# DLRM pairwise bilinear feature interaction followed by a three-layer MLP

A Trainium2 kernel in raw Bass, and a series of changes to it. Each change is traced through the code, then its result is given.

The batch runs in two halves of 512, and each half walks 16 steps over field pairs; step `g` has `g % FP + 1` groups, 272 groups in all. GPSIMD gathers embedding rows, the tensor engine transposes them into `xT`, and the scalar and vector engines split them and, with GPSIMD, the weights into high and low parts for the `project` matmuls. The vector engine multiplies each result in the three-slot ring `left` by `X`, and `reduce` sums the products into `z_sum`, which `copy_z` moves to `z` in chunks of 64 units; three MLP layers follow, the first of which reads `z`. Every engine but SP, which walks `loads`, walks the same list from `make_plan`, and counting semaphores order them, so a wait is safe when the work that feeds it stands earlier in that list.

## The inputs

The reference program's inputs, by name, type and shape:

~~~text
dense_ctx: float32 [1024, 16]
ids: int32 [1024, 32]
tbl_0: float32 [1000, 64]
tbl_1: float32 [1000, 64]
tbl_2: float32 [12500, 64]
tbl_3: float32 [1250, 64]
tbl_4: float32 [125000, 64]
tbl_5: float32 [125000, 64]
tbl_6: float32 [1000, 64]
tbl_7: float32 [1250, 64]
tbl_8: float32 [125000, 64]
tbl_9: float32 [1000, 64]
tbl_10: float32 [12500, 64]
tbl_11: float32 [12500, 64]
tbl_12: float32 [1000, 64]
tbl_13: float32 [1250, 64]
tbl_14: float32 [1250, 64]
tbl_15: float32 [1250, 64]
tbl_16: float32 [12500, 64]
tbl_17: float32 [12500, 64]
tbl_18: float32 [1250, 64]
tbl_19: float32 [1000, 64]
tbl_20: float32 [1250, 64]
tbl_21: float32 [12500, 64]
tbl_22: float32 [12500, 64]
tbl_23: float32 [1000, 64]
tbl_24: float32 [1250, 64]
tbl_25: float32 [1250, 64]
tbl_26: float32 [12500, 64]
tbl_27: float32 [1000, 64]
tbl_28: float32 [1000, 64]
tbl_29: float32 [1000, 64]
tbl_30: float32 [1000, 64]
tbl_31: float32 [1000, 64]
W_top1: float32 [512, 512]
b_top1: float32 [512]
W_top2: float32 [512, 256]
b_top2: float32 [256]
W_top3: float32 [256, 1]
L0_rec_W: float32 [496, 64, 64]
~~~

## The kernel

This version passes the check below.

~~~python
from contextlib import ExitStack
import numpy as np
import concourse.bass as bass
from concourse import mybir
ALU = mybir.AluOpType
ACT = mybir.ActivationFunctionType
F32 = mybir.dt.float32
F32R = mybir.dt.float32r
P = 128
B = 1024
F = 32
D = 64
FP = F // 2
HB = 512
HALVES = B // HB
BT = HB // P
NPAIR = F * (F - 1) // 2
NCTX = 16
STEPS = FP * HALVES
UNITS = 2 * NPAIR // 4 + FP // 2
CHUNK = 64
CHUNKS = UNITS // CHUNK
H1, H2 = 512, 256
MLP_BANKS = H1 // P + H2 // P + 1
RING = 3
REDUCE_LAG = 2
REDUCE_BATCH = 3
PRODS = REDUCE_LAG + REDUCE_BATCH
RAW = 2
WSLOTS = 4
GATHERS = 4
X_RING = 4
X_SLOTS = 20
RESIDENT = 6
PIECE = 8
SHARED = (13, 7)
FREE = (13, 9)
DVE_PIECES = 1
X_LATEST = 11
X_AHEAD = 6
X_APART = 2
LO_AFTER = (1, 3)
ROWS_AFTER = 2
ROWS_AT_ONCE = FP + 4
MLP_STEPS = (1, 2, 3)
def first_pair(i):
    return sum(F - 1 - a for a in range(i))
def step_of(g):
    return g // FP, FP - 1 - g % FP
def resident(g):
    return g % FP < RESIDENT
def fields_to_split(g):
    h, m = step_of(g)
    return [i for i in (2 * m + 1, 2 * m) if i < F - 1 and not (h and resident(g))]
def pool_splits(piece):
    g, i, a, n = piece
    h, s = divmod(g, FP)
    return s >= FREE[h] or (s >= SHARED[h] and a >= DVE_PIECES * PIECE)
def pieces_of_field(i):
    pairs = F - 1 - i
    return [(a, min(PIECE, pairs - a)) for a in range(0, pairs, PIECE)]
def groups_of_step(m):
    return [m] + list(range(FP - 1, m, -1))
def row_fields():
    rows = []
    for g in range(FP):
        m = step_of(g)[1]
        for k in groups_of_step(m):
            if k == m:
                rows.append((NPAIR + m, first_pair(2 * m)))
            else:
                for i in (2 * m, 2 * m + 1):
                    a = first_pair(i) + 2 * k - i - 1
                    rows.append((a, a + 1))
    return rows
def z_row(u):
    return 32 * (u % 4) + 2 * (u % CHUNK // 4)
def w1_rows():
    index = np.zeros((P, CHUNKS), np.int32)
    for u, (a, b) in enumerate(row_fields()):
        index[z_row(u), u // CHUNK] = a
        index[z_row(u) + 1, u // CHUNK] = b
    return index
def make_plan():
    groups, pieces, prepare = [], [], []
    units = 0
    for g in range(STEPS):
        for k in groups_of_step(step_of(g)[1]):
            groups.append((g, k, units))
            units += 1 if k == step_of(g)[1] else 2
        mine = []
        for i in fields_to_split(g):
            for a, n in pieces_of_field(i):
                mine.append(("split_w", len(pieces)))
                pieces.append((g, i, a, n))
        prepare.append((mine, [("transpose", g), ("split_x", (g, 0)), ("split_x", (g, 1))]))
    first = [next(G for G, x in enumerate(groups) if x[0] == g) for g in range(STEPS)] + [len(groups)]
    before = [[] for _ in groups]
    rows = [(odd, t) for odd in (0, 1) for t in range(BT)]
    for g in range(STEPS):
        w, x = prepare[g]
        if g == 0:
            before[0] += [("gather", (a, *row)) for a in range(GATHERS + 1) for row in rows] + w + x
            continue
        begin, end = first[g - 1], first[g]
        if g > FP // 2:
            end -= 2
        if g <= FP:
            rows_at = min(end, begin + 1)
            at = max(rows_at, end - X_LATEST)
        else:
            at = rows_at = min(end, max(first[g - X_RING + 1], end - X_AHEAD, at + X_APART))
        for n, piece in enumerate(w):
            before[begin + n * (end - begin) // len(w)].append(piece)
        before[at] += x[:1]
        if g + GATHERS < STEPS:
            for n, row in enumerate(rows):
                spot = rows_at + (ROWS_AFTER + n if g + GATHERS > ROWS_AT_ONCE else 0)
                before[spot].append(("gather", (g + GATHERS, *row)))
            if g + GATHERS == FP:
                before[rows_at].append(("gather_w1", 0))
        for late, split in zip(LO_AFTER, x[1:]):
            before[min(end, at + late)].append(split)
    plan, done, diagonal = [("context", h) for h in range(HALVES)], 0, -1
    def reduce_up_to(n):
        nonlocal done
        while done < n:
            plan.append(("reduce", done))
            done += 1
    for G, (g, k, u) in enumerate(groups):
        h, m = step_of(g)
        if k == m:
            reduce_up_to(diagonal + 1)
            diagonal = G
            if h and g % FP in MLP_STEPS:
                reduce_up_to(first[FP])
                n = MLP_STEPS.index(g % FP) + 1
                plan += [("layer1_early", 0)] * (n == 1) + [(f"layer{n}", 0)]
        plan += before[G]
        plan.append(("project", G))
        if G + 1 - done >= REDUCE_LAG + REDUCE_BATCH:
            reduce_up_to(done + REDUCE_BATCH)
    plan.append(("layer1_early", HALVES - 1))
    reduce_up_to(len(groups))
    plan += [(f"layer{n}", HALVES - 1) for n in (1, 2, 3)]
    return plan, groups, pieces
def dlrm_tower(nc, dense_ctx, ids, tables, W, W1, b1, W2, b2, W3, w1_index, out):
    plan, groups, pieces = make_plan()
    last_of_chunk = {}
    for G, (g, k, u) in enumerate(groups):
        n = 1 if k == step_of(g)[1] else 2
        for x in range(u, u + n):
            if x % CHUNK == CHUNK - 1:
                last_of_chunk[G] = x // CHUNK
    ctx = ExitStack()
    with ctx:
        def sb(name, shape, dt=F32):
            return ctx.enter_context(nc.sbuf_tensor(name, shape, dt))
        def sem(name):
            return ctx.enter_context(nc.semaphore(name))
        ids_sb = sb("ids_sb", [P, HALVES * BT, F], mybir.dt.int32)
        w1_index_sb = sb("w1_index_sb", [P, CHUNKS], mybir.dt.int32)
        context_rows = sb("context_rows", [P, HALVES * BT, NCTX])
        gathered = sb("gathered", [P, GATHERS, BT, 2, D])
        raw_w = sb("raw_w", [D, RAW, F - 1, D])
        w_split = sb("w_split", [P, WSLOTS, F, D], F32R)
        w_resident = sb("w_resident", [P, 2 * RESIDENT ** 2, D], F32R)
        x_hi = sb("x_hi", [P, X_RING, 2, HB], F32R)
        x_lo = sb("x_lo", [P, X_RING, 2, HB], F32R)
        X = sb("X", [P, X_SLOTS, HB])
        products = sb("products", [P, PRODS, 2, HB])
        diagonal = sb("diagonal", [P, HALVES, HB])
        ident = sb("ident", [P, P])
        ones_window = sb("ones_window", [P, 62])
        diag_window = sb("diag_window", [P, FP, 62])
        z = sb("z", [P, CHUNKS, HB])
        h1 = sb("h1", [P, H1 // P, HB])
        h2 = sb("h2", [P, H2 // P, HB])
        w1_sb = sb("w1_sb", [P, CHUNKS, H1])
        w2_sb = sb("w2_sb", [P, H1 // P, H2])
        w3_sb = sb("w3_sb", [P, H2 // P])
        b1_sb = sb("b1_sb", [P, H1 // P])
        b2_sb = sb("b2_sb", [P, H2 // P])
        y = h1[0:1, 0, :]
        left = ctx.enter_context(nc.psum_tensor("left", [P, RING, 2, HB], F32))
        xT = ctx.enter_context(nc.psum_tensor("xT", [P, HB], F32))
        z_sum = ctx.enter_context(nc.psum_tensor("z_sum", [P, HB], F32))
        ids_loaded = sem("ids_loaded")
        index_loaded = sem("index_loaded")
        context_loaded = sem("context_loaded")
        w1_loaded = sem("w1_loaded")
        mlp_loaded = sem("mlp_loaded")
        raw_loaded = [sem(f"raw_loaded{r}") for r in range(RAW)]
        rows_gathered = [sem(f"rows_gathered{r}") for r in range(GATHERS)]
        constants_zeroed = sem("constants_zeroed")
        ident_ready = sem("ident_ready")
        windows_ready = sem("windows_ready")
        diagonal_zeroed = sem("diagonal_zeroed")
        split_zeroed = sem("split_zeroed")
        transposed = sem("transposed")
        context_placed = sem("context_placed")
        x_hi_natural = sem("x_hi_natural")
        x_copied = sem("x_copied")
        x_lo_natural = sem("x_lo_natural")
        x_hi_doubled = sem("x_hi_doubled")
        x_lo_doubled = sem("x_lo_doubled")
        w_hi_ready = sem("w_hi_ready")
        w_lo_by_dve = sem("w_lo_by_dve")
        w_lo_by_pool = sem("w_lo_by_pool")
        projected = sem("projected")
        multiplied = sem("multiplied")
        reduced = sem("reduced")
        z_copied = sem("z_copied")
        layer_summed = sem("layer_summed")
        layer_copied = sem("layer_copied")
        y_stored = sem("y_stored")
        slot, freed, use, mlp_banks = {}, [], 0, 0
        for what, n in plan:
            if what == "project":
                slot[what, n] = use
                freed.append((multiplied, n + 1))
                use += 1
            elif what in ("layer1_early", "layer2", "layer3"):
                for piece in range(2 if what == "layer1_early" else 1):
                    slot[what.removesuffix("_early"), n, piece] = use
                    mlp_banks += 1 if what == "layer3" else 2
                    freed.append((layer_copied, mlp_banks))
                    use += 1
        def claim(eng, n):
            if n >= RING:
                eng.wait_ge(*freed[n - RING])
            return n % RING
        def groups_through(g):
            return sum(1 for x in groups if x[0] <= g)
        diag_group = [next(G for G, x in enumerate(groups) if x[0] == g) for g in range(STEPS)]
        last_use = {}
        for G, (g, k, u) in enumerate(groups):
            last_use[step_of(g)[0], k] = G
        def units_through(G):
            g, k, u = groups[G]
            return u + (1 if k == step_of(g)[1] else 2)
        loads = [(g, i) for g in range(STEPS) for i in fields_to_split(g)]
        last_piece = {x[:2]: n for n, x in enumerate(pieces)}
        def weights(g, i, part, cell, n):
            s = g % FP
            if resident(g):
                at = 2 * (s * s + (s + 1) * (i % 2)) + cell
                return w_resident[part, at:at + n, :]
            return w_split[part, i % WSLOTS, cell:cell + n, :]
        def wait_w_lo(eng, n):
            by_pool = sum(pool_splits(x) for x in pieces[:n + 1])
            by_dve = n + 1 - by_pool
            if by_pool:
                eng.wait_ge(w_lo_by_pool, by_pool)
            if by_dve:
                eng.wait_ge(w_lo_by_dve, by_dve)
        def x_slot(h, k):
            return (FP * h + FP - 1 - k) % X_SLOTS
        block = ctx.enter_context(nc.Block())
        def split_w_lo(eng, n, made):
            g, i, a, pairs = pieces[n]
            load = loads.index((g, i))
            eng.wait_ge(w_hi_ready, n + 1)
            cell = a + 1 - i % 2
            eng.tensor_tensor(weights(g, i, slice(D, P), cell, pairs), raw_w[:, load % RAW, a:a + pairs, :],
                              weights(g, i, slice(0, D), cell, pairs).bitcast(F32), ALU.subtract).then_inc(made, 1)
        @block.sync
        def _(sp):
            sp.dma_start(ids_sb[:, :, :], ids.rearrange("(t p) f -> p t f", p=P)).then_inc(ids_loaded, 16)
            sp.dma_start(context_rows[:, :, :], dense_ctx.rearrange("(t p) f -> p t f", p=P)).then_inc(context_loaded, 16)
            sp.dma_start(w1_index_sb[:, :], w1_index).then_inc(index_loaded, 16)
            for n, (g, i) in enumerate(loads):
                if n >= RAW:
                    wait_w_lo(sp, last_piece[loads[n - RAW]])
                a, pairs = first_pair(i), F - 1 - i
                sp.dma_start(raw_w[:, n % RAW, 0:pairs, :],
                             W[a:a + pairs].rearrange("p d e -> d p e")).then_inc(raw_loaded[n % RAW], 16)
                if n == 6:
                    sp.dma_start(w2_sb[:, :, :], W2.rearrange("(c p) n -> p c n", p=P)).then_inc(mlp_loaded, 16)
                    with nc.allow_non_contiguous_dma(reason="a few hundred words"):
                        sp.dma_start(w3_sb[:, :], W3.rearrange("(c p) n -> p (c n)", p=P)).then_inc(mlp_loaded, 16)
                        sp.dma_start(b1_sb[:, :], b1.rearrange("(c p) -> p c", p=P)).then_inc(mlp_loaded, 16)
                        sp.dma_start(b2_sb[:, :], b2.rearrange("(c p) -> p c", p=P)).then_inc(mlp_loaded, 16)
            for h in range(HALVES):
                sp.wait_ge(layer_copied, MLP_BANKS * (h + 1))
                sp.dma_start(out[h * HB:(h + 1) * HB, :].rearrange("b o -> o b"), y).then_inc(y_stored, 16)
            sp.wait_ge(y_stored, 16 * HALVES)
        @block.gpsimd
        def _(pool):
            nc.gpsimd.memset(ident[:, :], 0.0).then_inc(constants_zeroed, 1)
            nc.gpsimd.memset(ones_window[:, :], 0.0).then_inc(constants_zeroed, 1)
            nc.gpsimd.memset(diag_window[:, :, :], 0.0).then_inc(constants_zeroed, 1)
            pool.wait_ge(constants_zeroed, 3)
            nc.gpsimd.affine_select(out=ident[:, :], in_=ident[:, :], compare_op=ALU.not_equal, fill=1.0, base=0,
                                    pattern=[[-1, P]], channel_multiplier=1).then_inc(ident_ready, 1)
            pool.wait_ge(ids_loaded, 16)
            def gather(g, odd, t):
                h, m = step_of(g)
                f = 2 * m + odd
                if g >= GATHERS and (odd, t) == (0, 0):
                    pool.wait_ge(transposed, HALVES + g - GATHERS + 1)
                pool.indirect_dma_start(
                    out=gathered[:, g % GATHERS, t, odd, :], out_offset=None, in_=tables[f],
                    in_offset=bass.IndirectOffsetOnAxis(ap=ids_sb[:, h * BT + t, f:f + 1], axis=0),
                ).then_inc(rows_gathered[g % GATHERS], 16)
            def gather_w1():
                pool.wait_ge(index_loaded, 16)
                for c in range(CHUNKS):
                    pool.indirect_dma_start(
                        out=w1_sb[:, c, :], out_offset=None, in_=W1,
                        in_offset=bass.IndirectOffsetOnAxis(ap=w1_index_sb[:, c:c + 1], axis=0),
                    ).then_inc(w1_loaded, 16)
            for what, n in plan:
                if what == "gather":
                    gather(*n)
                elif what == "gather_w1":
                    gather_w1()
                elif what == "split_w" and pool_splits(pieces[n]):
                    split_w_lo(pool, n, w_lo_by_pool)
        @block.vector
        def _(dve):
            nc.vector.memset(diagonal[:, :, :], 0.0).then_inc(diagonal_zeroed, 1)
            nc.vector.memset(w_split[:, 0:WSLOTS:2, 0, :].bitcast(F32), 0.0).then_inc(split_zeroed, 1)
            for g in range(RESIDENT):
                nc.vector.memset(weights(g, 2 * step_of(g)[1], slice(0, P), 0, 1).bitcast(F32), 0.0).then_inc(split_zeroed, 1)
            dve.wait_ge(constants_zeroed, 3)
            nc.vector.memset(ones_window[0:D, 30:31], 1.0).then_inc(windows_ready, 1)
            nc.vector.memset(ones_window[D:P, 31:32], 1.0).then_inc(windows_ready, 1)
            nc.vector.memset(diag_window[D:P, :, 31:32], 1.0).then_inc(windows_ready, 1)
            dve.wait_ge(ident_ready, 1)
            nc.vector.tensor_copy(diag_window[0:NCTX, :, 30], ident[0:NCTX, 0:FP]).then_inc(windows_ready, 1)
            def split_x(g, odd):
                dve.wait_ge(x_hi_natural, 2 * (g + 1))
                dve.wait_ge(x_copied, g + 1)
                h, m = step_of(g)
                if g >= X_RING:
                    dve.wait_ge(projected, groups_through(g - X_RING))
                at = slice(D * odd, D * odd + D)
                nc.vector.tensor_tensor(x_lo[at, g % X_RING, odd, :], X[at, x_slot(h, m), :],
                                        x_hi[at, g % X_RING, odd, :].bitcast(F32), ALU.subtract).then_inc(x_lo_natural, 1)
            def multiply(G):
                g, k, u = groups[G]
                h, m = step_of(g)
                s = slot["project", G] % RING
                dve.wait_ge(projected, G + 1)
                if k == m:
                    if g % FP == 0:
                        dve.wait_ge(context_placed, h + 1)
                    else:
                        dve.wait_ge(reduced, units_through(diag_group[g - 1]))
                    nc.vector.tensor_tensor(diagonal[D:P, h, :], left[D:P, s, 0, :], X[D:P, x_slot(h, k), :],
                                            ALU.mult).then_inc(multiplied, 1)
                    return
                if G >= PRODS:
                    dve.wait_ge(reduced, units_through(G - PRODS))
                nc.vector.tensor_tensor(products[:, G % PRODS, :, :], left[:, s, :, :],
                                        X[:, x_slot(h, k):x_slot(h, k) + 1, :].to_broadcast([P, 2, HB]), ALU.mult).then_inc(multiplied, 1)
            for what, n in plan:
                if what == "split_x":
                    split_x(*n)
                elif what == "split_w" and not pool_splits(pieces[n]):
                    split_w_lo(dve, n, w_lo_by_dve)
                elif what == "project":
                    multiply(n)
        @block.scalar
        def _(act):
            def place_context(h):
                act.wait_ge(transposed, h + 1)
                act.wait_ge(diagonal_zeroed, 1)
                nc.scalar.activation(diagonal[0:NCTX, h, :], xT[0:NCTX, :], ACT.Copy).then_inc(context_placed, 1)
            def read_transposed(g):
                h, m = step_of(g)
                act.wait_ge(transposed, HALVES + g + 1)
                if g >= X_RING:
                    act.wait_ge(projected, groups_through(g - X_RING))
                for odd in (0, 1):
                    at = slice(D * odd, D * odd + D)
                    nc.scalar.activation(x_hi[at, g % X_RING, odd, :], xT[at, :], ACT.Copy).then_inc(x_hi_natural, 1)
                if g >= X_SLOTS:
                    act.wait_ge(multiplied, last_use[step_of(g - X_SLOTS)] + 1)
                nc.scalar.activation(X[:, x_slot(h, m), :], xT[:, :], ACT.Copy).then_inc(x_copied, 1)
                for odd in (0, 1):
                    at, other = slice(D * odd, D * odd + D), slice(D - D * odd, P - D * odd)
                    nc.scalar.activation(x_hi[other, g % X_RING, odd, :], xT[at, :], ACT.Copy).then_inc(x_hi_doubled, 1)
            def double_lo(g, odd):
                act.wait_ge(x_lo_natural, 2 * g + odd + 1)
                at, other = slice(D * odd, D * odd + D), slice(D - D * odd, P - D * odd)
                nc.scalar.activation(x_lo[other, g % X_RING, odd, :], x_lo[at, g % X_RING, odd, :].bitcast(F32),
                                     ACT.Copy).then_inc(x_lo_doubled, 1)
            def round_w(n):
                g, i, a, pairs = pieces[n]
                load = loads.index((g, i))
                act.wait_ge(raw_loaded[load % RAW], 16 * (load // RAW + 1))
                if g >= 2:
                    act.wait_ge(projected, groups_through(g - 2))
                nc.scalar.activation(weights(g, i, slice(0, D), a + 1 - i % 2, pairs),
                                     raw_w[:, load % RAW, a:a + pairs, :], ACT.Copy).then_inc(w_hi_ready, 1)
            def copy_z(G):
                c = last_of_chunk[G]
                act.wait_ge(reduced, CHUNK * (c + 1))
                if c >= CHUNKS:
                    act.wait_ge(layer_summed, MLP_BANKS * (c // CHUNKS - 1) + H1 // P)
                nc.scalar.activation(z[:, c % CHUNKS, :], z_sum[:, :], ACT.Copy).then_inc(z_copied, 1)
            def relu(what, h, piece):
                s = slot[what, h, piece] % RING
                n = MLP_BANKS * h + {"layer1": 0, "layer2": H1 // P}[what] + 2 * piece
                act.wait_ge(mlp_loaded, 64)
                if what == "layer1" and h:
                    act.wait_ge(y_stored, 16 * h)
                for j in (0, 1):
                    c = 2 * piece + j
                    to, bias = (h1, b1_sb) if what == "layer1" else (h2, b2_sb)
                    act.wait_ge(layer_summed, n + j + 1)
                    nc.scalar.activation(to[:, c, :], left[:, s, j, :], ACT.Relu,
                                         bias=bias[:, c:c + 1]).then_inc(layer_copied, 1)
            for what, n in plan:
                if what == "context":
                    place_context(n)
                elif what == "transpose":
                    read_transposed(n)
                elif what == "split_x":
                    double_lo(*n)
                elif what == "split_w":
                    round_w(n)
                elif what == "reduce" and n in last_of_chunk:
                    copy_z(n)
                elif what in ("layer1", "layer2"):
                    for piece in range(2 if what == "layer1" else 1):
                        relu(what, n, piece)
                elif what == "layer3":
                    act.wait_ge(layer_summed, MLP_BANKS * (n + 1))
                    nc.scalar.activation(y, left[0:1, slot[what, n, 0] % RING, 0, :],
                                         ACT.Copy).then_inc(layer_copied, 1)
        @block.tensor
        def _(pe):
            def transpose_context(h):
                if h == 0:
                    pe.wait_ge(ident_ready, 1)
                    pe.wait_ge(context_loaded, 16)
                else:
                    pe.wait_ge(context_placed, h)
                for t in range(BT):
                    ins = nc.tensor.transpose(xT[0:NCTX, t * P:(t + 1) * P], context_rows[:, h * BT + t, :], ident[:, :])
                ins.then_inc(transposed, 1)
            def transpose_x(g):
                pe.wait_ge(rows_gathered[g % GATHERS], 16 * 2 * BT * (g // GATHERS + 1))
                if g == 0:
                    pe.wait_ge(context_placed, HALVES)
                else:
                    pe.wait_ge(x_hi_doubled, 2 * g)
                for t in range(BT):
                    ins = nc.tensor.transpose(xT[:, t * P:(t + 1) * P],
                                              gathered[:, g % GATHERS, t, :, :].rearrange("p a d -> p (a d)"), ident[:, :])
                ins.then_inc(transposed, 1)
            def project(G):
                g, k, u = groups[G]
                m = step_of(g)[1]
                if k == m:
                    pe.wait_ge(x_hi_doubled, 2 * (g + 1))
                    pe.wait_ge(x_lo_doubled, 2 * (g + 1))
                    if fields_to_split(g):
                        wait_w_lo(pe, last_piece[g, 2 * m])
                    pe.wait_ge(split_zeroed, 1 + RESIDENT)
                s = claim(pe, slot["project", G])
                for odd in ([0] if k == m else [0, 1]):
                    w = weights(g, 2 * m + odd, slice(0, P), 2 * (k - m - odd), 2).rearrange("p a e -> p (a e)")
                    nc.tensor.matmul(left[:, s, odd, :], w, x_hi[:, g % X_RING, odd, :], start=True, stop=False)
                    ins = nc.tensor.matmul(left[:, s, odd, :], w, x_lo[:, g % X_RING, odd, :], start=False, stop=True)
                ins.then_inc(projected, 1)
            def reduce(G):
                g, k, u = groups[G]
                h, m = step_of(g)
                if G == 0:
                    pe.wait_ge(windows_ready, 4)
                pe.wait_ge(multiplied, G + 1)
                told = 0
                for j in range(1 if k == m else 2):
                    v = u + j
                    q, t = v % 4, v % CHUNK // 4
                    if v % CHUNK == 0 and v:
                        pe.wait_ge(z_copied, v // CHUNK)
                    window = diag_window[:, m, :] if k == m else ones_window[:, :]
                    ins = nc.tensor.matmul(z_sum[32 * q:32 * q + 32, :], window[:, 30 - 2 * t:62 - 2 * t],
                                           diagonal[:, h, :] if k == m else products[:, G % PRODS, j, :],
                                           start=(t == 0), stop=(t == CHUNK // 4 - 1))
                    if v % CHUNK == CHUNK - 1 and v + 1 < units_through(G):
                        ins.then_inc(reduced, 1)
                        told += 1
                ins.then_inc(reduced, j + 1 - told)
            def layer1(h, early):
                pe.wait_ge(w1_loaded, 16 * CHUNKS)
                pe.wait_ge(z_copied, CHUNKS * (h + 1) - early)
                for piece in (0, 1):
                    s = claim(pe, slot["layer1", h, piece]) if early else slot["layer1", h, piece] % RING
                    for j in (0, 1):
                        n = 2 * piece + j
                        for c in range(CHUNKS - 1) if early else [CHUNKS - 1]:
                            ins = nc.tensor.matmul(left[:, s, j, :], w1_sb[:, c, n * P:(n + 1) * P], z[:, c, :],
                                                   start=(c == 0), stop=(c == CHUNKS - 1))
                        if not early:
                            ins.then_inc(layer_summed, 1)
            def layer2(h):
                pe.wait_ge(mlp_loaded, 64)
                s = claim(pe, slot["layer2", h, 0])
                for n in range(H2 // P):
                    for c in range(H1 // P):
                        if n == 0:
                            pe.wait_ge(layer_copied, MLP_BANKS * h + c + 1)
                        ins = nc.tensor.matmul(left[:, s, n, :], w2_sb[:, c, n * P:(n + 1) * P], h1[:, c, :],
                                               start=(c == 0), stop=(c == H1 // P - 1))
                    ins.then_inc(layer_summed, 1)
            def layer3(h):
                s = claim(pe, slot["layer3", h, 0])
                for c in range(H2 // P):
                    pe.wait_ge(layer_copied, MLP_BANKS * h + H1 // P + c + 1)
                    ins = nc.tensor.matmul(left[0:1, s, 0, :], w3_sb[:, c:c + 1], h2[:, c, :],
                                           start=(c == 0), stop=(c == H2 // P - 1))
                ins.then_inc(layer_summed, 1)
            for what, n in plan:
                if what == "context":
                    transpose_context(n)
                elif what == "transpose":
                    transpose_x(n)
                elif what == "project":
                    project(n)
                elif what == "reduce":
                    reduce(n)
                elif what in ("layer1_early", "layer1"):
                    layer1(n, what == "layer1_early")
                elif what == "layer2":
                    layer2(n)
                elif what == "layer3":
                    layer3(n)
def kernel(**inputs):
    import concourse.bacc as _bacc
    from concourse.bass_utils import run_bass_kernel_spmd as _run
    nc = _bacc.Bacc("TRN2", target_bir_lowering=False, num_devices=1)
    arrays = {}
    def given(name, a):
        a = np.ascontiguousarray(a)
        arrays[f"in_{name}_dram"] = a
        return nc.dram_tensor(f"in_{name}_dram", a.shape, mybir.dt.from_np(a.dtype), kind="ExternalInput").ap()
    tables = [given(f"tbl_{f}", inputs[f"tbl_{f}"]) for f in range(F)]
    args = [given(n, inputs[n]) for n in ("L0_rec_W", "W_top1", "b_top1", "W_top2", "b_top2", "W_top3")]
    ctx_and_ids = [given(n, inputs[n]) for n in ("dense_ctx", "ids")]
    index = given("w1_rows", w1_rows())
    out = nc.dram_tensor("out_0_dram", (B, 1), F32, kind="ExternalOutput").ap()
    dlrm_tower(nc, *ctx_and_ids, tables, *args, index, out)
    r = _run(nc, [arrays], core_ids=[0])
    return r.results[0]["out_0_dram"]
~~~

## The check

Each version is built for the chip and then run in the instruction-level simulator with its race detector on. The run must end, and the outputs must be finite and agree with the reference within bounds. A version can fail by a data race (a PSUM bank conflict among them), a semaphore race, a deadlock, NaN or inf, wrong values, a read of memory that it has not written, or a refusal by the build. The simulator fills memory that was never written with NaN and refuses most reads of bytes that still belong to an earlier tile.

## Change 1, to the kernel above

~~~diff
--- before.py
+++ after.py
@@ -174,14 +174,14 @@
         ones_window = sb("ones_window", [P, 62])
         diag_window = sb("diag_window", [P, FP, 62])
         z = sb("z", [P, CHUNKS, HB])
-        h1 = sb("h1", [P, H1 // P, HB])
+        h1 = z
         h2 = sb("h2", [P, H2 // P, HB])
         w1_sb = sb("w1_sb", [P, CHUNKS, H1])
         w2_sb = sb("w2_sb", [P, H1 // P, H2])
         w3_sb = sb("w3_sb", [P, H2 // P])
         b1_sb = sb("b1_sb", [P, H1 // P])
         b2_sb = sb("b2_sb", [P, H2 // P])
-        y = h1[0:1, 0, :]
+        y = h2[0:1, 0, :]
         left = ctx.enter_context(nc.psum_tensor("left", [P, RING, 2, HB], F32))
         xT = ctx.enter_context(nc.psum_tensor("xT", [P, HB], F32))
         z_sum = ctx.enter_context(nc.psum_tensor("z_sum", [P, HB], F32))
@@ -399,14 +399,16 @@
                 c = last_of_chunk[G]
                 act.wait_ge(reduced, CHUNK * (c + 1))
                 if c >= CHUNKS:
-                    act.wait_ge(layer_summed, MLP_BANKS * (c // CHUNKS - 1) + H1 // P)
+                    act.wait_ge(layer_summed, MLP_BANKS * (c // CHUNKS) - 1)
                 nc.scalar.activation(z[:, c % CHUNKS, :], z_sum[:, :], ACT.Copy).then_inc(z_copied, 1)
             def relu(what, h, piece):
                 s = slot[what, h, piece] % RING
                 n = MLP_BANKS * h + {"layer1": 0, "layer2": H1 // P}[what] + 2 * piece
                 act.wait_ge(mlp_loaded, 64)
-                if what == "layer1" and h:
+                if what == "layer2" and h:
                     act.wait_ge(y_stored, 16 * h)
+                if what == "layer1":
+                    act.wait_ge(layer_summed, MLP_BANKS * h + H1 // P)
                 for j in (0, 1):
                     c = 2 * piece + j
                     to, bias = (h1, b1_sb) if what == "layer1" else (h2, b2_sb)
~~~

The change makes `h1` the same buffer as `z`, moves `y` into `h2`, and alters the waits in `copy_z` and `relu` accordingly. Two things are to be checked: whether `relu` writes `h1` only after every `layer1` matmul of that half has read `z`, and whether `copy_z` refills `z` in the second half only after `layer2` of the first half has read `h1`.

Per half, `layer1` raises `layer_summed` four times, `layer2` twice and `layer3` once. All seven sit on matmuls, which complete in program order, as the Trainium skill's page "TensorE: Matmul & The Clock Gate" states. `relu` for `layer1` waits for `MLP_BANKS * h + H1 // P`, which is 4 and then 11, before its first write to `h1`. The fourth increment sits on the last matmul that reads `z`. None of the four sums needs a `relu`, because both `claim` calls look three ring uses back, at `multiplied`. The wait is met, and every read of `z` is over by then.

`copy_z` with `c` from 4 to 7 waits for `MLP_BANKS * (c // CHUNKS) - 1` = 6 = 4 + 2, the second sum of `layer2`. Chunk 4 closes at unit 319, in the last group of step 23, and `layer2` stands at step 18. The count arrives, and `h1` has been read.

`y` is written to `h2` after `layer_summed` 7, when `layer3` has read `h2`. The second half's `relu` for `layer2` waits for `y_stored` 16 before it rewrites that row.

Verdict: it passes the check.

Result: the version passed the check.

## Change 2, to the kernel above

~~~diff
--- before.py
+++ after.py
@@ -33,16 +33,24 @@
 X_SLOTS = 20
 RESIDENT = 6
 PIECE = 8
-SHARED = (13, 7)
-FREE = (13, 9)
+SOME_BY_POOL = (13,7)
+ALL_BY_POOL = (13,9)
 DVE_PIECES = 1
-X_LATEST = 11
-X_AHEAD = 6
-X_APART = 2
-LO_AFTER = (1, 3)
-ROWS_AFTER = 2
-ROWS_AT_ONCE = FP + 4
-MLP_STEPS = (1, 2, 3)
+MLP_STEPS = (1,2,3)
+SPREAD = 10
+SOON = 1
+APART = 2
+LO0 = 3
+LO1 = 3
+G0 = 2
+GSTEP = 1
+GLEAD = 4
+WPULL = 0
+LATE = 100
+GEND = 0
+GFROM = 6
+GRATE = 8
+GOFF = 0
 def first_pair(i):
     return sum(F - 1 - a for a in range(i))
 def step_of(g):
@@ -54,8 +62,10 @@
     return [i for i in (2 * m + 1, 2 * m) if i < F - 1 and not (h and resident(g))]
 def pool_splits(piece):
     g, i, a, n = piece
-    h, s = divmod(g, FP)
-    return s >= FREE[h] or (s >= SHARED[h] and a >= DVE_PIECES * PIECE)
+    half, s = divmod(g, FP)
+    if s >= ALL_BY_POOL[half]:
+        return True
+    return s >= SOME_BY_POOL[half] and a // PIECE >= DVE_PIECES
 def pieces_of_field(i):
     pairs = F - 1 - i
     return [(a, min(PIECE, pairs - a)) for a in range(0, pairs, PIECE)]
@@ -106,21 +116,25 @@
         if g > FP // 2:
             end -= 2
         if g <= FP:
-            rows_at = min(end, begin + 1)
-            at = max(rows_at, end - X_LATEST)
+            at = min(end, max(begin + SOON, end - LATE))
+            early = min(end, begin + SOON)
         else:
-            at = rows_at = min(end, max(first[g - X_RING + 1], end - X_AHEAD, at + X_APART))
+            at = min(end, max(first[g - X_RING + 1], end - SPREAD, at + APART))
+            early = at
         for n, piece in enumerate(w):
-            before[begin + n * (end - begin) // len(w)].append(piece)
+            spot = max(0, begin - WPULL + n * (end - begin) // len(w))
+            before[spot].append(piece)
         before[at] += x[:1]
         if g + GATHERS < STEPS:
             for n, row in enumerate(rows):
-                spot = rows_at + (ROWS_AFTER + n if g + GATHERS > ROWS_AT_ONCE else 0)
+                spot = early + (GSTEP * n + G0 if g + GATHERS > FP + GLEAD else 0)
+                if g + GATHERS < GEND:
+                    spot = max(spot, first[GFROM] + (len(rows) * (g + GATHERS - GFROM - 1) + n) * GRATE // 8 - GOFF)
                 before[spot].append(("gather", (g + GATHERS, *row)))
             if g + GATHERS == FP:
-                before[rows_at].append(("gather_w1", 0))
-        for late, split in zip(LO_AFTER, x[1:]):
-            before[min(end, at + late)].append(split)
+                before[at].append(("gather_w1", 0))
+        before[min(end, at + LO0)] += x[1:2]
+        before[min(end, at + LO1)] += x[2:]
     plan, done, diagonal = [("context", h) for h in range(HALVES)], 0, -1
     def reduce_up_to(n):
         nonlocal done
~~~

The change renames the schedule constants and places the `transpose`, `split_x` and `gather` entries at other points of the plan. Two things are to be checked: whether each `transpose` and `split_x` stands after the projections that `X_RING` makes it wait for and before its own step's first `project`, and whether each `gather` stands after the `transpose` that frees its `gathered` slot.

Up to step 16, `end - LATE` is at most 34 and never exceeds `begin + SOON`, so `at` and `early` are the same entry, `min(end, begin + 1)`. For steps 17 to 23, `at` is 125, 127, 136, 138, 140, 145 and 152; after that it is `end - 10`. `read_transposed` waits for `projected` to reach `first[g - 3]`: 105, 120, 136, 137, 139, 142 and 146 for those seven steps. No `at` is smaller. Both `split_x` entries stand at `min(end, at + 3)`, `end` never exceeds `first[g]`, and `before[G]` precedes `project` G. Each step is therefore prepared in time.

`gather` for step `g + 4` waits for `transposed` to reach `HALVES + g + 1`, which is the transpose of step `g`. Steps 0 to 4 keep their rows in `before[0]`, as before the change. For `g` of 1 and more, the rows are appended to `before[early]` after `x[:1]`, or from step 21 on to entries `at + 2` to `at + 9`. Both lie behind that transpose. Step 21's rows end at entry 134, and its transpose stands at 140. `GEND` is 0, so the `max` on `spot` never applies.

Verdict: it passes the check.

Result: the version passed the check.

## Change 3, on top of change 2

~~~diff
--- before.py
+++ after.py
@@ -33,24 +33,19 @@
 X_SLOTS = 20
 RESIDENT = 6
 PIECE = 8
-SOME_BY_POOL = (13,7)
+SOME_BY_POOL = (13,9)
 ALL_BY_POOL = (13,9)
 DVE_PIECES = 1
-MLP_STEPS = (1,2,3)
-SPREAD = 10
+MLP_STEPS = (2,3,4)
+SPREAD = 12
 SOON = 1
-APART = 2
+APART = 4
 LO0 = 3
-LO1 = 3
-G0 = 2
+LO1 = 4
+G0 = 1
 GSTEP = 1
-GLEAD = 4
+GLEAD = 0
 WPULL = 0
-LATE = 100
-GEND = 0
-GFROM = 6
-GRATE = 8
-GOFF = 0
 def first_pair(i):
     return sum(F - 1 - a for a in range(i))
 def step_of(g):
@@ -116,21 +111,16 @@
         if g > FP // 2:
             end -= 2
         if g <= FP:
-            at = min(end, max(begin + SOON, end - LATE))
-            early = min(end, begin + SOON)
+            at = min(end, begin + SOON)
         else:
             at = min(end, max(first[g - X_RING + 1], end - SPREAD, at + APART))
-            early = at
         for n, piece in enumerate(w):
             spot = max(0, begin - WPULL + n * (end - begin) // len(w))
             before[spot].append(piece)
         before[at] += x[:1]
         if g + GATHERS < STEPS:
             for n, row in enumerate(rows):
-                spot = early + (GSTEP * n + G0 if g + GATHERS > FP + GLEAD else 0)
-                if g + GATHERS < GEND:
-                    spot = max(spot, first[GFROM] + (len(rows) * (g + GATHERS - GFROM - 1) + n) * GRATE // 8 - GOFF)
-                before[spot].append(("gather", (g + GATHERS, *row)))
+                before[at + (GSTEP * n + G0 if g + GATHERS > FP + GLEAD else 0)].append(("gather", (g + GATHERS, *row)))
             if g + GATHERS == FP:
                 before[at].append(("gather_w1", 0))
         before[min(end, at + LO0)] += x[1:2]
@@ -146,15 +136,13 @@
         if k == m:
             reduce_up_to(diagonal + 1)
             diagonal = G
-            if h and g % FP in MLP_STEPS:
+            if h and g % FP in (2, 3, 4):
                 reduce_up_to(first[FP])
-                n = MLP_STEPS.index(g % FP) + 1
-                plan += [("layer1_early", 0)] * (n == 1) + [(f"layer{n}", 0)]
+                plan.append((f"layer{g % FP - 1}", 0))
         plan += before[G]
         plan.append(("project", G))
         if G + 1 - done >= REDUCE_LAG + REDUCE_BATCH:
             reduce_up_to(done + REDUCE_BATCH)
-    plan.append(("layer1_early", HALVES - 1))
     reduce_up_to(len(groups))
     plan += [(f"layer{n}", HALVES - 1) for n in (1, 2, 3)]
     return plan, groups, pieces
@@ -195,7 +183,7 @@
         w3_sb = sb("w3_sb", [P, H2 // P])
         b1_sb = sb("b1_sb", [P, H1 // P])
         b2_sb = sb("b2_sb", [P, H2 // P])
-        y = h1[0:1, 0, :]
+        y = sb("y", [1, HALVES, HB])
         left = ctx.enter_context(nc.psum_tensor("left", [P, RING, 2, HB], F32))
         xT = ctx.enter_context(nc.psum_tensor("xT", [P, HB], F32))
         z_sum = ctx.enter_context(nc.psum_tensor("z_sum", [P, HB], F32))
~~~

The change retunes the schedule constants, removes the `layer1_early` entries from the plan, and gives `y` its own buffer of shape `[1, HALVES, HB]`. Two things are to be checked: whether `slot` still receives its `"layer1"` entries and `layer1` still sums every chunk of `z`, and whether the uses of `y` in `layer3` and the output DMA fit its new shape.

`slot` gets its `"layer1"` keys only from `layer1_early` entries, through `what.removesuffix("_early")`. The plan now holds none, so `slot["layer1", 0, 0]` is missing, and `layer1` alone would sum only chunk `CHUNKS - 1`. That is a fault, but the lookup sits in the engine bodies, which come after every allocation.

`layer3` and the output DMA pass `y` whole, 1024 elements against 512, a mismatch that also lies in those bodies. `y = sb("y", [1, HALVES, HB])` runs before them, and before `slot` exists.

Per partition, the buffers ahead of it take 40,960 bytes (`X`), 32,768 (`w_split`), 20,480 (`products`), 18,432 (`w_resident`), 32,768 (`x_hi`, `x_lo`), 15,872 (`raw_w`), 32,768 (`gathered`, `z`, `h1`, `w1_sb`), 12,288 (`diagonal`, `h2`, `w2_sb`), 3,968 (`diag_window`) and 2,344 for the rest: 212,648. The Trainium skill's page "SBUF — State Buffer" leaves about 208 KiB usable, 212,992 bytes. At most 344 remain. `y` needs 2 × 512 × 4 = 4,096, reserved on all 128 partitions although it has one row, so the allocation is refused.

Verdict: the build refuses it.

Result: the version was refused by the build.

~~~text
AssertionError: ran out of SBUF while allocating tensor y (dt.float32[1, 2, 512]); need 4096B, have 120B (base=229224, top=229344)
  line 550, in kernel: dlrm_tower(nc, *ctx_and_ids, tables, *args, index, out)
  line 186, in dlrm_tower: y = sb("y", [1, HALVES, HB])
  line 160, in sb: return ctx.enter_context(nc.sbuf_tensor(name, shape, dt))
~~~
